# Group-norm chain between batches: work split between the vector and GpSimd engines, double-buffered logit matrix, bias written in place, rescheduled steps and semaphore counts

A Trainium2 kernel in raw Bass, reviewed for correctness before it was run.

## The reference

~~~python
import numpy as np
import jax
import jax.numpy as jnp
def _softmax(x, axis=-1):
    return jax.nn.softmax(x, axis=axis)
def _gelu(x):
    return jax.nn.gelu(x, approximate=True)
def _silu(x):
    return jax.nn.silu(x)
def _sigmoid(x):
    return jax.nn.sigmoid(x)
def _layernorm(x, axis=-1, eps=1e-5):
    m = jnp.mean(x, axis=axis, keepdims=True)
    v = jnp.var(x, axis=axis, keepdims=True)
    return (x - m) / jnp.sqrt(v + eps)
def _scatter_add(tgt, idx, src, axis=0):
    return tgt.at[idx].add(src)
def _segment_sum(src, seg, n):
    return jax.ops.segment_sum(src, seg, n)
kernel_name = 'mk_conv_preact_d1_conv_nhwc128_34a615'
def setup_inputs(seed: int = 0):
    np.random.seed(seed)
    _w = jnp.asarray
    def _rec_inputs():
        import jax
        import jax.numpy as jnp
        _gk = jax.random.key(seed)
        x = -1.904e-05 + 0.9999 * jax.random.normal(jax.random.fold_in(_gk, 1), (8, 200, 288, 128), jnp.float32)
        return x
    x = _rec_inputs()
    def _L0_conv_setup():
        import jax, jax.numpy as jnp
        import numpy as np
        B, N, L, D, K = (8, 200, 288, 128, 128)
        key = jax.random.key(seed)
        ks = jax.random.split(key, 6)
        s = 1.0 / np.sqrt(D)
        return {'X': jax.random.normal(ks[0], (B, N, L, D), dtype=jnp.float32), 'pattern': jax.random.normal(ks[1], (K, D), dtype=jnp.float32), 'Wq': jax.random.normal(ks[2], (D, D), dtype=jnp.float32) * s, 'bq': jax.random.normal(ks[3], (D,), dtype=jnp.float32) * s, 'Wk': jax.random.normal(ks[4], (D, D), dtype=jnp.float32) * s, 'bk': jax.random.normal(ks[5], (D,), dtype=jnp.float32) * s}
    _L0_conv_all = _L0_conv_setup()
    _L0_conv_in = {k: v for k, v in _L0_conv_all.items() if k in ('pattern', 'Wq', 'bq', 'Wk', 'bk', )}
    del _L0_conv_all
    return {
        "x": x,
        "L0_conv_pattern": _L0_conv_in["pattern"],
        "L0_conv_Wq": _L0_conv_in["Wq"],
        "L0_conv_bq": _L0_conv_in["bq"],
        "L0_conv_Wk": _L0_conv_in["Wk"],
        "L0_conv_bk": _L0_conv_in["bk"],
    }
def reference(x, L0_conv_pattern, L0_conv_Wq, L0_conv_bq, L0_conv_Wk, L0_conv_bk):
    import jax
    import jax.numpy as jnp
    def _L0_conv_ref(X, pattern, Wq, bq, Wk, bk):
        import jax, jax.numpy as jnp
        import numpy as np
        B, N, L, D, K = (8, 200, 288, 128, 128)
        pat_k = pattern @ Wk.T + bk
        qry = jnp.einsum('bnld,ed->bnle', X, Wq) + bq
        temperature = jnp.sqrt(jnp.asarray(D, dtype=X.dtype))
        weight = jnp.einsum('kd,bnld->bnlk', pat_k, qry) / temperature
        weight = jax.nn.softmax(weight, axis=3)
        w_X = jnp.einsum('bnlk,kd->bnld', weight, pattern)
        return w_X
    def _gn(v, G=32, eps=1e-5):
        B_, H_, W_, C_ = v.shape
        g = v.reshape(B_, H_, W_, G, C_ // G)
        m = jnp.mean(g, axis=(1, 2, 4), keepdims=True)
        s = jnp.var(g, axis=(1, 2, 4), keepdims=True)
        return ((g - m) / jnp.sqrt(s + eps)).reshape(v.shape)
    def _ln_c(v, eps=1e-6):
        m = jnp.mean(v, axis=-1, keepdims=True)
        s = jnp.var(v, axis=-1, keepdims=True)
        return (v - m) / jnp.sqrt(s + eps)
    def _ln_t(v, eps=1e-5):
        m = jnp.mean(v, axis=-1, keepdims=True)
        s = jnp.var(v, axis=-1, keepdims=True)
        return (v - m) / jnp.sqrt(s + eps)
    def _to_tokens(v):
        B_, H_, W_, C_ = v.shape
        return v.reshape(B_, H_ * W_, C_)
    def _from_tokens(t, like):
        return t.reshape(like.shape)
    x = x + _L0_conv_ref(_gn(x), L0_conv_pattern, L0_conv_Wq, L0_conv_bq, L0_conv_Wk, L0_conv_bk)
    return x
_drawn_inputs = setup_inputs
def setup_inputs(seed=0):
    import zlib
    import numpy as np
    out = dict(_drawn_inputs(seed))
    spreads = {}
    factors = {'L0_conv_bq': 4.64, 'L0_conv_bk': 8.0}
    for name, (base, spread) in spreads.items():
        noise = np.random.default_rng([zlib.crc32(name.encode()), seed]).standard_normal(out[name].shape)
        drawn = base * np.exp(spread * noise) if base else spread * noise
        out[name] = jnp.asarray(drawn.astype(out[name].dtype))
    for name, factor in factors.items():
        out[name] = (out[name] * factor).astype(out[name].dtype)
    return out
~~~

## The kernel before

This version passed the check below.

~~~python
from contextlib import ExitStack
import concourse.bass as bass
from concourse import mybir
ALU = mybir.AluOpType
ACT = mybir.ActivationFunctionType
F32 = mybir.dt.float32
AX_X = mybir.AxisListType.X
P = 128
TILES = 3
GROUP_CHUNK = 3
CHUNK_T = TILES * GROUP_CHUNK
CHUNKS = 10
BODY = GROUP_CHUNK * CHUNKS
SLAB_CHUNKS = 5
SLAB_T = CHUNK_T * SLAB_CHUNKS
SLAB_BUFS = 5
RESIDENT = 4
RES_CHUNKS = RESIDENT * SLAB_CHUNKS
RES_BODIES = RES_CHUNKS // CHUNKS
NG = 32
EPS = 1e-5
XBUFS = CHUNKS
REFILL_LAG = 9
RING = 3
BANKS = 2
LOWEST = -3.0e38
LEAD = 4
def program(nc, x, pattern, Wq, bq, Wk, bk, out):
    B, H, W_, C = x.shape
    K = pattern.shape[0]
    assert C == P and K == P
    tokens = H * W_
    batch_t = tokens // P
    batch_chunks = batch_t // CHUNK_T
    bodies = batch_chunks // CHUNKS
    slabs = batch_chunks // SLAB_CHUNKS
    assert batch_t == bodies * CHUNKS * CHUNK_T and slabs == 2 * SLAB_BUFS and RES_BODIES * CHUNKS == RES_CHUNKS
    assert tokens == P * batch_t
    all_bodies = B * bodies
    CW = C // NG
    W1 = C + 1
    inv_sqrt_d = float(C) ** -0.5
    half_count = SLAB_T * CW // 2
    means = slabs * 2
    x_chunks = x.rearrange("b h w c -> (b h w c)").rearrange("(n p f) -> n p f", p=P, f=CHUNK_T * C)
    out_chunks = out.rearrange("b h w c -> (b h w c)").rearrange("(n p f) -> n p f", p=P, f=CHUNK_T * C)
    with ExitStack() as ctx:
        def sb(name, shape, dt=F32):
            return ctx.enter_context(nc.sbuf_tensor(name, shape, dt))
        def sem(name):
            return ctx.enter_context(nc.semaphore(name))
        slab = sb("slab", [P, SLAB_BUFS, SLAB_CHUNKS, CHUNK_T * C])
        x_sb = sb("x_sb", [P, XBUFS, CHUNK_T * C])
        xT_sb = sb("xT_sb", [P, RING, TILES * P])
        shift_sb = sb("shift_sb", [P, RING, TILES * K])
        top = sb("top", [P, RING, TILES])
        prob_sb = sb("prob_sb", [P, RING, TILES * P])
        y_sb = sb("y_sb", [P, RING, TILES * C])
        rsum = sb("rsum", [P, RING, TILES])
        ident = sb("ident", [P, P])
        mean_w = sb("mean_w", [P, P])
        pat_aug = sb("pat_aug", [P, W1])
        Wq_sb = sb("Wq_sb", [P, C])
        Wk_sb = sb("Wk_sb", [P, C])
        bq_sb = sb("bq_sb", [P, 1])
        bk_sb = sb("bk_sb", [P, 1])
        WkT_sb = sb("WkT_sb", [P, P])
        patT_sb = sb("patT_sb", [P, P])
        patkT_sb = sb("patkT_sb", [P, K])
        A_sb = sb("A_sb", [P, K])
        bias_c = sb("bias_c", [P, K])
        M_sb = sb("M_sb", [P, K])
        bias_sb = sb("bias_sb", [P, K])
        M_next = sb("M_next", [P, K])
        bias_next = sb("bias_next", [P, K])
        stats = sb("stats", [P, NG, slabs, 6])
        mean_sum = sb("mean_sum", [P, NG])
        dev = sb("dev", [P, NG, means])
        dev2 = sb("dev2", [P, NG, means])
        spread = sb("spread", [P, NG, means])
        spread_sum = sb("spread_sum", [P, NG])
        by_channel = sb("by_channel", [P, 2, NG, CW])
        neg_mean = sb("neg_mean", [P, 1])
        var_eps = sb("var_eps", [P, 1])
        minus_half = sb("minus_half", [P, 1])
        rstd = sb("rstd", [P, 1])
        def banks(name):
            return ctx.enter_context(nc.psum_tensor(name, [P, BANKS, 512], F32))
        xT_ps = banks("xT_ps")
        logit_ps = banks("logit_ps")
        turn_ps = banks("turn_ps")
        mix_ps = banks("mix_ps")
        x_turned = sem("x_turned")
        x_cols = sem("x_cols")
        logits_ready = sem("logits_ready")
        maxed = sem("maxed")
        shifted = sem("shifted")
        logits_turned = sem("logits_turned")
        probs = sem("probs")
        mixed = sem("mixed")
        recips = sem("recips")
        scaled = sem("scaled")
        added = sem("added")
        per_group = [x_turned, x_cols, logits_ready, maxed, shifted, logits_turned,
                     probs, mixed, recips, scaled, added]
        x_loaded = [sem(f"x_loaded{i}") for i in range(XBUFS)]
        out_stored = [sem(f"out_stored{i}") for i in range(2)]
        slab_loaded = [sem(f"slab_loaded{i}") for i in range(SLAB_BUFS)]
        slab_used = sem("slab_used")
        consts_loaded = sem("consts_loaded")
        pool_const = sem("pool_const")
        vec_const = sem("vec_const")
        set_pe = sem("set_pe")
        set_dve = sem("set_dve")
        norm_pe = sem("norm_pe")
        norm_dve = sem("norm_dve")
        norm_pool = sem("norm_pool")
        block = ctx.enter_context(nc.Block())
        def done(g):
            return g + 1 + LEAD
        def work_chunk(a):
            return batch_chunks - RES_CHUNKS + a if a < RES_CHUNKS else a - RES_CHUNKS
        def x_place(a):
            if a < RES_CHUNKS:
                return slab[:, (slabs - RESIDENT + a // SLAB_CHUNKS) % SLAB_BUFS, a % SLAB_CHUNKS, :]
            return x_sb[:, a % XBUFS, :]
        def x_columns(it, k):
            cols = slice(k % GROUP_CHUNK * TILES * C, (k % GROUP_CHUNK + 1) * TILES * C)
            return x_place(first_chunk(it) + k // GROUP_CHUNK)[:, cols]
        def first_chunk(it):
            return it * CHUNKS if isinstance(it, int) and it < RES_BODIES else RES_CHUNKS
        def slab_landed(b, j):
            return (b * (slabs // SLAB_BUFS) + j // SLAB_BUFS + 1) * 16 * SLAB_CHUNKS
        def steps(n, first, count, stages):
            for k in range(first, first + count):
                for f, lag in stages:
                    if k >= lag:
                        f(n, k - lag)
        def drain_steps(n, stages):
            for k in range(BODY, BODY + max(lag for _, lag in stages)):
                for f, lag in stages:
                    if k - lag < BODY:
                        f(n, k - lag)
        def all_batches(eng, fill, unrolled, stages, drain_stages=None):
            def first_bodies(b, unrolled, ahead):
                for it in range(unrolled):
                    steps(b * bodies + it, fill, BODY, stages(b, it, ahead))
                if unrolled < bodies - 1:
                    with eng.Fori(unrolled, bodies - 1) as it:
                        steps(b * bodies + it, fill, BODY, stages(b, it, ahead))
            steps(0, 0, fill, stages(0, 0, False))
            with eng.Fori(0, B - 1) as b:
                first_bodies(b, unrolled, True)
                steps(b * bodies + (bodies - 1), fill, BODY, stages(b, bodies - 1, True))
            first_bodies(B - 1, min(unrolled, RES_BODIES), False)
            last = stages(B - 1, bodies - 1, False)
            steps(all_bodies - 1, fill, BODY - fill, last)
            drain_steps(all_bodies - 1, drain_stages or last)
        def tile(ap, buf, t, width=P, step=P):
            return ap[:, buf, t * step:t * step + width]
        NORM_PE, NORM_DVE = 3, 13
        MEAN_AT, MOMENTS_AT, BIAS_AT = 24, 26, 29
        RSTD_AT = 22
        SPARE = TILES * K
        @block.sync
        def _(sp):
            for dst, src in ((Wk_sb[:, :], Wk), (pat_aug[:, 0:C], pattern), (Wq_sb[:, :], Wq),
                             (bq_sb[:, :], bq.rearrange("(p a) -> p a", a=1)),
                             (bk_sb[:, :], bk.rearrange("(p a) -> p a", a=1))):
                sp.dma_start(dst, src).then_inc(consts_loaded, 16)
            def load_piece(b, j, i):
                sp.dma_start(slab[:, j % SLAB_BUFS, i, :],
                             x_chunks[b * batch_chunks + (j * SLAB_CHUNKS + i)]).then_inc(slab_loaded[j % SLAB_BUFS], 16)
            def load_slab(b, j):
                for i in range(SLAB_CHUNKS):
                    load_piece(b, j, i)
            def load_again(b, i):
                sp.dma_start(x_sb[:, i % XBUFS, :], x_chunks[b * batch_chunks + i]).then_inc(x_loaded[i % XBUFS], 16)
            for j in range(SLAB_BUFS):
                load_slab(0, j)
            for j in range(SLAB_BUFS, slabs):
                sp.wait_ge(slab_used, j - SLAB_BUFS + 1)
                load_slab(0, j)
            for i in range(XBUFS):
                load_again(0, i)
            sp.wait_ge(slab_used, SLAB_BUFS + 1)
            load_slab(1, 0)
            with_work = {2: (1, 5), 3: (1, 6), 4: (1, 7), 5: (1, 8), 6: (1, 9), 7: (2, 0)}
            def wait_stored(b, a):
                sp.wait_ge(out_stored[a % 2], (b * (batch_chunks // 2) + (a // 2 + 1)) * 16)
            def refill(b, a, ahead):
                if a < RES_CHUNKS:
                    if ahead:
                        load_piece(b + 1, 1 + a // SLAB_CHUNKS, a % SLAB_CHUNKS)
                else:
                    nxt = a - RES_CHUNKS + XBUFS
                    if nxt < batch_chunks - RES_CHUNKS:
                        load_again(b, nxt)
                    elif ahead:
                        load_again(b + 1, nxt - (batch_chunks - RES_CHUNKS))
            def batch(b, ahead):
                for a in range(batch_chunks):
                    sp.wait_ge(added, done(b * (bodies * BODY) + (a * GROUP_CHUNK + GROUP_CHUNK - 1)))
                    sp.dma_start(out_chunks[b * batch_chunks + work_chunk(a)],
                                 x_place(a)).then_inc(out_stored[a % 2], 16)
                    step, j = with_work.get(a // SLAB_CHUNKS, (B, 0))
                    if step <= ahead:
                        if a % SLAB_CHUNKS == 0:
                            sp.wait_ge(slab_used, (b + step) * slabs + (j - SLAB_BUFS + 1))
                        load_piece(b + step, j, a % SLAB_CHUNKS)
                    if a > 0:
                        wait_stored(b, a - 1)
                        refill(b, a - 1, ahead)
                wait_stored(b, batch_chunks - 1)
                refill(b, batch_chunks - 1, ahead)
            with sp.Fori(0, B - 2) as b:
                batch(b, 2)
            batch(B - 2, 1)
            batch(B - 1, 0)
        @block.gpsimd
        def _(pool):
            for s in per_group:
                pool.sem_inc(s, LEAD)
            pool.memset(ident[:, :], 0.0).then_inc(pool_const, 1)
            pool.memset(mean_w[:, :], 1.0 / (P * means)).then_inc(pool_const, 1)
            pool.memset(minus_half[:, :], -0.5).then_inc(pool_const, 1)
            pool.wait_ge(pool_const, 3)
            pool.affine_select(out=ident[:, :], in_=ident[:, :], compare_op=ALU.not_equal, fill=1.0,
                               base=0, pattern=[[-1, P]], channel_multiplier=1).then_inc(pool_const, 1)
            def inverse_std(b):
                pool.wait_ge(norm_dve, b * NORM_DVE + 9)
                pool.tensor_tensor(rstd[:, :], var_eps[:, :], minus_half[:, :], ALU.pow).then_inc(norm_pool, 1)
            def body(b, it, ahead):
                n = b * bodies + it
                for k in range(BODY):
                    if ahead and k == RSTD_AT:
                        inverse_std(b + 1)
                    pool.wait_ge(scaled, done(n * BODY + k))
                    pool.tensor_tensor(x_columns(it, k), x_columns(it, k), y_sb[:, k % RING, :],
                                       ALU.add).then_inc(added, 1)
            def batch(b, ahead):
                for it in range(RES_BODIES):
                    body(b, it, False)
                with pool.Fori(RES_BODIES, bodies - 1) as it:
                    body(b, it, False)
                body(b, bodies - 1, ahead)
            inverse_std(0)
            with pool.Fori(0, B - 1) as b:
                batch(b, True)
            batch(B - 1, False)
        @block.scalar
        def _(act):
            def evacuate_x(n, k):
                g = n * BODY + k
                act.wait_ge(x_turned, done(g))
                act.wait_ge(logits_ready, done(g - RING))
                act.activation(xT_sb[:, k % RING, :], xT_ps[:, k % BANKS, 0:TILES * P],
                               ACT.Copy).then_inc(x_cols, 1)
            def exponential(n, k):
                g = n * BODY + k
                act.wait_ge(logits_turned, done(g))
                act.wait_ge(mixed, done(g - RING))
                act.activation(prob_sb[:, k % RING, :], turn_ps[:, k % BANKS, 0:TILES * P],
                               ACT.Exp).then_inc(probs, 1)
            def scale(n, k):
                g = n * BODY + k
                act.wait_ge(recips, done(g))
                act.wait_ge(added, done(g - RING))
                for t in range(TILES):
                    last = act.activation(tile(y_sb, k % RING, t), tile(mix_ps, k % BANKS, t, C, W1),
                                          ACT.Copy, scale=rsum[:, k % RING, t:t + 1])
                last.then_inc(scaled, 1)
            stages = [(evacuate_x, 0), (scale, 4), (exponential, 2)]
            all_batches(act, 4, 0, lambda b, it, ahead: stages)
        @block.vector
        def _(dve):
            dve.memset(pat_aug[:, C:W1], 1.0).then_inc(vec_const, 1)
            dve.wait_ge(set_pe, 1)
            dve.tensor_copy(WkT_sb[:, :], xT_ps[:, 0, 0:P]).then_inc(set_dve, 1)
            dve.tensor_copy(patT_sb[:, :], xT_ps[:, 0, P:2 * P]).then_inc(set_dve, 1)
            dve.wait_ge(set_pe, 2)
            dve.tensor_scalar(patkT_sb[:, :], logit_ps[:, 0, 0:K], bk_sb[:, 0:1], None, ALU.add).then_inc(set_dve, 1)
            dve.wait_ge(set_pe, 3)
            dve.tensor_scalar(A_sb[:, :], turn_ps[:, 0, 0:K], inv_sqrt_d, None, ALU.mult).then_inc(set_dve, 1)
            dve.tensor_scalar(bias_c[:, :], turn_ps[:, 0, K:2 * K], inv_sqrt_d, None, ALU.mult).then_inc(set_dve, 1)
            def slab_stats(buf, j, group):
                view = slab[:, buf].rearrange("p i (t g e) -> p (i t) g e", g=NG, e=CW)
                return dve.bn_stats(stats[:, group, j, :], view[:, :, group, :])
            RECIP_LAG = 3
            def normalisation(b):
                step = [0]
                def link(ins):
                    step[0] += 1
                    ins.then_inc(norm_dve, 1)
                    dve.wait_ge(norm_dve, b * NORM_DVE + step[0])
                def by_channels(i, s):
                    link(dve.tensor_copy(by_channel[:, i], s[:, :].unsqueeze(2).broadcast_to((P, NG, CW))))
                part = stats[:, :, :, :].rearrange("p g s (h f) -> p g (s h) f", f=3)
                def sum_of_means():
                    dve.wait_ge(slab_used, (b + 1) * slabs)
                    link(dve.tensor_reduce(mean_sum[:, :], part[:, :, :, 1], AX_X, ALU.add))
                    by_channels(0, mean_sum)
                def deviations():
                    dve.wait_ge(norm_pe, b * NORM_PE + 1)
                    mean = logit_ps[:, MEAN_AT % BANKS, SPARE:SPARE + NG].unsqueeze(2).broadcast_to((P, NG, means))
                    link(dve.tensor_tensor(dev[:, :, :], part[:, :, :, 1], mean, ALU.subtract))
                def squares():
                    link(dve.tensor_tensor(dev2[:, :, :], dev[:, :, :], dev[:, :, :], ALU.mult))
                    link(dve.scalar_tensor_tensor(out=spread[:, :, :], in0=part[:, :, :, 2],
                                                  scalar=1.0 / half_count, in1=dev2[:, :, :],
                                                  op0=ALU.mult, op1=ALU.add))
                def sum_of_squares():
                    link(dve.tensor_reduce(spread_sum[:, :], spread[:, :, :], AX_X, ALU.add))
                    by_channels(1, spread_sum)
                def moments():
                    dve.wait_ge(norm_pe, b * NORM_PE + 2)
                    got = logit_ps[:, MOMENTS_AT % BANKS, SPARE:SPARE + 2]
                    link(dve.tensor_scalar(neg_mean[:, :], got[:, 0:1], -1.0, None, ALU.mult))
                    link(dve.tensor_scalar(var_eps[:, :], got[:, 1:2], EPS, None, ALU.add))
                def scale_rows():
                    dve.wait_ge(norm_pool, b + 1)
                    link(dve.tensor_scalar(M_next[:, :], A_sb[:, :], rstd[:, 0:1], None, ALU.mult))
                def bias():
                    dve.wait_ge(norm_pe, b * NORM_PE + 3)
                    link(dve.tensor_tensor(bias_next[:, :], logit_ps[:, BIAS_AT % BANKS, SPARE:SPARE + K],
                                           bias_c[:, :], ALU.add))
                def switch():
                    link(dve.tensor_copy(M_sb[:, :], M_next[:, :]))
                return {MEAN_AT - 1: [sum_of_means], MEAN_AT: [deviations, squares],
                        MOMENTS_AT - 1: [sum_of_squares], MOMENTS_AT: [moments], BIAS_AT - 1: [scale_rows],
                        BIAS_AT: [bias, switch]}
            def switch_bias(b):
                dve.tensor_copy(bias_sb[:, :], bias_next[:, :]).then_inc(norm_dve, 1)
                dve.wait_ge(norm_dve, (b + 1) * NORM_DVE)
            def shift(n, k, between=()):
                g = n * BODY + k
                dve.wait_ge(logits_ready, done(g))
                for f in between:
                    f()
                if k >= RECIP_LAG:
                    reciprocal(n, k - RECIP_LAG)
                for t in range(TILES):
                    own = tile(logit_ps, k % BANKS, t)
                    last = dve.tensor_tensor_reduce(own, own, bias_sb[:, :], 1.0, LOWEST, ALU.add, ALU.max,
                                                    top[:, k % RING, t:t + 1])
                last.then_inc(maxed, 1)
                dve.wait_ge(maxed, done(g))
                dve.wait_ge(logits_turned, done(g - RING))
                dve.tensor_tensor(shift_sb[:, k % RING, :].rearrange("p (t k) -> p t k", t=TILES),
                                  logit_ps[:, k % BANKS, 0:TILES * K].rearrange("p (t k) -> p t k", t=TILES),
                                  top[:, k % RING, :].unsqueeze(2).broadcast_to((P, TILES, K)),
                                  ALU.subtract).then_inc(shifted, 1)
            def reciprocal(n, k):
                g = n * BODY + k
                dve.wait_ge(mixed, done(g))
                dve.wait_ge(scaled, done(g - RING))
                sums = mix_ps[:, k % BANKS, 0:TILES * W1].rearrange("p (t c) -> p t c", t=TILES)[:, :, C]
                dve.reciprocal(rsum[:, k % RING, :], sums).then_inc(recips, 1)
            stats_at = [0] + [j * GROUP_CHUNK * SLAB_CHUNKS + REFILL_LAG for j in range(1, RESIDENT)]
            even_from = RESIDENT * GROUP_CHUNK * SLAB_CHUNKS + REFILL_LAG
            stats_end = (bodies - 1) * BODY + MEAN_AT - 1 - RECIP_LAG
            stats_at += [even_from + (stats_end - even_from) * i // (slabs - RESIDENT)
                         for i in range(slabs - RESIDENT + 1)]
            def stages(b, it, ahead):
                norm = normalisation(b + 1) if ahead and it == bodies - 1 else {}
                def statistics(_, k):
                    at = it * BODY + (k - RECIP_LAG)
                    if at >= stats_end:
                        return
                    j = max(i for i in range(slabs) if stats_at[i] <= at)
                    begin, span = stats_at[j], stats_at[j + 1] - stats_at[j]
                    if at == begin:
                        dve.wait_ge(slab_loaded[j % SLAB_BUFS], slab_landed(b + 1, j))
                    for group in range((at - begin) * NG // span, (at - begin + 1) * NG // span):
                        last = slab_stats(j % SLAB_BUFS, j, group)
                        if group == NG - 1:
                            last.then_inc(slab_used, 1)
                def shift_and_norm(n, k):
                    if norm and k == BODY:
                        switch_bias(b + 1)
                    shift(n, k, norm.get(k, ()))
                return [(shift_and_norm, 0)] + ([(statistics, 0)] if ahead else [])
            with dve.Fori(0, slabs // SLAB_BUFS) as h:
                for buf in range(SLAB_BUFS):
                    dve.wait_ge(slab_loaded[buf], 16 * SLAB_CHUNKS * (h + 1))
                    for group in range(NG):
                        last = slab_stats(buf, h * SLAB_BUFS + buf, group)
                    last.then_inc(slab_used, 1)
            for fs in normalisation(0).values():
                for f in fs:
                    f()
            switch_bias(0)
            all_batches(dve, RECIP_LAG, bodies - 1, stages, [(reciprocal, RECIP_LAG)])
        @block.tensor
        def _(pe):
            pe.wait_ge(consts_loaded, 16 * 5)
            pe.wait_ge(pool_const, 4)
            pe.wait_ge(vec_const, 1)
            pe.transpose(xT_ps[:, 0, 0:P], Wk_sb[:, :], ident[:, :])
            pe.transpose(xT_ps[:, 0, P:2 * P], pat_aug[:, 0:C], ident[:, :]).then_inc(set_pe, 1)
            pe.wait_ge(set_dve, 2)
            pe.matmul(logit_ps[:, 0, 0:K], WkT_sb[:, :], patT_sb[:, :], start=True, stop=True).then_inc(set_pe, 1)
            pe.wait_ge(set_dve, 3)
            pe.matmul(turn_ps[:, 0, 0:K], Wq_sb[:, :], patkT_sb[:, :], start=True, stop=True)
            pe.matmul(turn_ps[:, 0, K:2 * K], bq_sb[:, :].broadcast_to((P, P)), patkT_sb[:, :],
                      start=True, stop=True).then_inc(set_pe, 1)
            pe.wait_ge(set_dve, 5)
            def norm_product(b, k):
                if k == MEAN_AT:
                    pe.wait_ge(norm_dve, b * NORM_DVE + 1)
                    pe.matmul(logit_ps[:, k % BANKS, SPARE:SPARE + NG], mean_w[:, :], mean_sum[:, :],
                              start=True, stop=True).then_inc(norm_pe, 1)
                if k == MOMENTS_AT:
                    pe.wait_ge(norm_dve, b * NORM_DVE + 7)
                    for i in range(2):
                        last = pe.matmul(logit_ps[:, k % BANKS, SPARE + i:SPARE + i + 1],
                                         by_channel[:, i].rearrange("p g e -> p (g e)"),
                                         mean_w[:, 0:1], start=True, stop=True)
                    last.then_inc(norm_pe, 1)
                if k == BIAS_AT:
                    pe.wait_ge(norm_dve, b * NORM_DVE + 10)
                    pe.matmul(logit_ps[:, k % BANKS, SPARE:SPARE + K], neg_mean[:, :].broadcast_to((P, P)),
                              M_next[:, :], start=True, stop=True).then_inc(norm_pe, 1)
                if k == BODY:
                    pe.wait_ge(norm_dve, b * NORM_DVE + 12)
            def turn_x(n, k, b, it):
                if k >= BODY:
                    k_next, k = k, k - BODY
                    b, it = (b + 1, 0) if isinstance(it, int) and it == bodies - 1 else (b, it + 1)
                    g = n * BODY + k_next
                else:
                    g = n * BODY + k
                if first_chunk(it) == RES_CHUNKS and k % GROUP_CHUNK == 0:
                    pe.wait_ge(x_loaded[k // GROUP_CHUNK], (b * (bodies - RES_BODIES) + (it - (RES_BODIES - 1))) * 16)
                pe.wait_ge(x_cols, done(g - BANKS))
                x_now = x_columns(it, k)
                for t in range(TILES):
                    last = pe.transpose(tile(xT_ps, k % BANKS, t), x_now[:, t * C:(t + 1) * C], ident[:, :])
                last.then_inc(x_turned, 1)
            def logits(n, k, next_batch=None):
                g = n * BODY + k
                pe.wait_ge(x_cols, done(g))
                pe.wait_ge(shifted, done(g - BANKS))
                if next_batch is not None:
                    norm_product(next_batch, k)
                for t in range(TILES):
                    last = pe.matmul(tile(logit_ps, k % BANKS, t), tile(xT_sb, k % RING, t), M_sb[:, :],
                                     start=True, stop=True)
                last.then_inc(logits_ready, 1)
            def turn_logits(n, k):
                g = n * BODY + k
                pe.wait_ge(shifted, done(g))
                pe.wait_ge(probs, done(g - BANKS))
                for t in range(TILES):
                    last = pe.transpose(tile(turn_ps, k % BANKS, t), tile(shift_sb, k % RING, t), ident[:, :])
                last.then_inc(logits_turned, 1)
            def mix(n, k):
                g = n * BODY + k
                pe.wait_ge(probs, done(g))
                pe.wait_ge(scaled, done(g - BANKS))
                for t in range(TILES):
                    last = pe.matmul(tile(mix_ps, k % BANKS, t, W1, W1), tile(prob_sb, k % RING, t), pat_aug[:, :],
                                     start=True, stop=True)
                last.then_inc(mixed, 1)
            def stages(b, it, ahead):
                carried = b + 1 if ahead and isinstance(it, int) and it == bodies - 1 else None
                return [(lambda n, k: turn_x(n, k, b, it), 0), (lambda n, k: logits(n, k, carried), 1),
                        (turn_logits, 2), (mix, 3)]
            for k in (MEAN_AT, MOMENTS_AT, BIAS_AT, BODY):
                norm_product(0, k)
            all_batches(pe, 3, RES_BODIES, stages)
_INS = ['x', 'L0_conv_pattern', 'L0_conv_Wq', 'L0_conv_bq', 'L0_conv_Wk', 'L0_conv_bk']
_OUTS = [((8, 200, 288, 128), 'float32')]
def kernel(**inputs):
    import numpy as _np
    import concourse.bacc as _bacc
    from concourse import mybir as _mybir
    from concourse.bass_utils import run_bass_kernel_spmd as _run
    nc = _bacc.Bacc("TRN2", target_bir_lowering=False, num_devices=1)
    arrays, args = {}, []
    for name in _INS:
        a = _np.ascontiguousarray(inputs[name])
        arrays[f"in_{name}_dram"] = a
        args.append(nc.dram_tensor(f"in_{name}_dram", a.shape, _mybir.dt.from_np(a.dtype), kind="ExternalInput").ap())
    for i, (shape, dtype) in enumerate(_OUTS):
        dt = _mybir.dt.from_np(_np.dtype(dtype))
        args.append(nc.dram_tensor(f"out_{i}_dram", shape, dt, kind="ExternalOutput").ap())
    program(nc, *args)
    r = _run(nc, [arrays], core_ids=[0])
    got = tuple(r.results[0][f"out_{i}_dram"] for i in range(len(_OUTS)))
    return got[0]
~~~

## The change

The change shortens the normalisation chain that the vector engine runs inside the last body of each batch. Weighting the within-slab variances, squaring the deviations and summing both move to GpSimd. `M_sb` gets two slots chosen by batch parity, so the next matrix is written straight into the idle slot, and the bias product moves to group `BODY`, so `bias_sb` is written directly. The copies through `M_next` and `bias_next` disappear, and the `NORM_*` counts and step positions are adjusted to match.

~~~diff
--- before.py
+++ after.py
@@ -68,12 +68,10 @@
         patT_sb = sb("patT_sb", [P, P])
         patkT_sb = sb("patkT_sb", [P, K])
         A_sb = sb("A_sb", [P, K])
         bias_c = sb("bias_c", [P, K])
-        M_sb = sb("M_sb", [P, K])
+        M_sb = sb("M_sb", [P, 2, K])
         bias_sb = sb("bias_sb", [P, K])
-        M_next = sb("M_next", [P, K])
-        bias_next = sb("bias_next", [P, K])
         stats = sb("stats", [P, NG, slabs, 6])
         mean_sum = sb("mean_sum", [P, NG])
         dev = sb("dev", [P, NG, means])
         dev2 = sb("dev2", [P, NG, means])
@@ -82,8 +80,9 @@
         by_channel = sb("by_channel", [P, 2, NG, CW])
         neg_mean = sb("neg_mean", [P, 1])
         var_eps = sb("var_eps", [P, 1])
         minus_half = sb("minus_half", [P, 1])
+        part_weight = sb("part_weight", [P, NG])
         rstd = sb("rstd", [P, 1])
         def banks(name):
             return ctx.enter_context(nc.psum_tensor(name, [P, BANKS, 512], F32))
         xT_ps = banks("xT_ps")
@@ -128,8 +127,10 @@
             cols = slice(k % GROUP_CHUNK * TILES * C, (k % GROUP_CHUNK + 1) * TILES * C)
             return x_place(first_chunk(it) + k // GROUP_CHUNK)[:, cols]
         def first_chunk(it):
             return it * CHUNKS if isinstance(it, int) and it < RES_BODIES else RES_CHUNKS
+        def batch_at(b, it, k):
+            return b + 1 if k >= BODY and isinstance(it, int) and it == bodies - 1 else b
         def slab_landed(b, j):
             return (b * (slabs // SLAB_BUFS) + j // SLAB_BUFS + 1) * 16 * SLAB_CHUNKS
         def steps(n, first, count, stages):
             for k in range(first, first + count):
@@ -157,11 +158,10 @@
             steps(all_bodies - 1, fill, BODY - fill, last)
             drain_steps(all_bodies - 1, drain_stages or last)
         def tile(ap, buf, t, width=P, step=P):
             return ap[:, buf, t * step:t * step + width]
-        NORM_PE, NORM_DVE = 3, 13
-        MEAN_AT, MOMENTS_AT, BIAS_AT = 24, 26, 29
-        RSTD_AT = 22
+        NORM_PE, NORM_DVE, NORM_POOL = 3, 9, 4
+        MEAN_AT, MOMENTS_AT, BIAS_AT = 24, 27, BODY
         SPARE = TILES * K
         @block.sync
         def _(sp):
             for dst, src in ((Wk_sb[:, :], Wk), (pat_aug[:, 0:C], pattern), (Wq_sb[:, :], Wq),
@@ -220,22 +220,35 @@
         @block.gpsimd
         def _(pool):
             for s in per_group:
                 pool.sem_inc(s, LEAD)
+            pool.memset(part_weight[:, :], 1.0 / half_count).then_inc(pool_const, 1)
             pool.memset(ident[:, :], 0.0).then_inc(pool_const, 1)
             pool.memset(mean_w[:, :], 1.0 / (P * means)).then_inc(pool_const, 1)
             pool.memset(minus_half[:, :], -0.5).then_inc(pool_const, 1)
-            pool.wait_ge(pool_const, 3)
+            pool.wait_ge(pool_const, 4)
             pool.affine_select(out=ident[:, :], in_=ident[:, :], compare_op=ALU.not_equal, fill=1.0,
                                base=0, pattern=[[-1, P]], channel_multiplier=1).then_inc(pool_const, 1)
+            def own_variances(b):
+                pool.wait_ge(norm_dve, b * NORM_DVE + 1)
+                own = stats[:, :, :, :].rearrange("p g s (h f) -> p g (s h) f", f=3)[:, :, :, 2]
+                weight = part_weight[:, :].unsqueeze(2).broadcast_to((P, NG, means))
+                pool.tensor_tensor(spread[:, :, :], own, weight, ALU.mult).then_inc(norm_pool, 1)
+            def squares(b):
+                pool.wait_ge(norm_dve, b * NORM_DVE + 3)
+                pool.tensor_tensor(dev2[:, :, :], dev[:, :, :], dev[:, :, :], ALU.mult).then_inc(norm_pool, 1)
+            def both(b):
+                pool.wait_ge(norm_pool, b * NORM_POOL + 2)
+                pool.tensor_tensor(spread[:, :, :], spread[:, :, :], dev2[:, :, :], ALU.add).then_inc(norm_pool, 1)
             def inverse_std(b):
-                pool.wait_ge(norm_dve, b * NORM_DVE + 9)
+                pool.wait_ge(norm_dve, b * NORM_DVE + 7)
                 pool.tensor_tensor(rstd[:, :], var_eps[:, :], minus_half[:, :], ALU.pow).then_inc(norm_pool, 1)
+            norm = {MEAN_AT - 4: [own_variances], MEAN_AT - 3: [squares, both], MOMENTS_AT - 4: [inverse_std]}
             def body(b, it, ahead):
                 n = b * bodies + it
                 for k in range(BODY):
-                    if ahead and k == RSTD_AT:
-                        inverse_std(b + 1)
+                    for f in norm.get(k, ()) if ahead else ():
+                        f(b + 1)
                     pool.wait_ge(scaled, done(n * BODY + k))
                     pool.tensor_tensor(x_columns(it, k), x_columns(it, k), y_sb[:, k % RING, :],
                                        ALU.add).then_inc(added, 1)
             def batch(b, ahead):
@@ -243,9 +256,11 @@
                     body(b, it, False)
                 with pool.Fori(RES_BODIES, bodies - 1) as it:
                     body(b, it, False)
                 body(b, bodies - 1, ahead)
-            inverse_std(0)
+            for fs in norm.values():
+                for f in fs:
+                    f(0)
             with pool.Fori(0, B - 1) as b:
                 batch(b, True)
             batch(B - 1, False)
         @block.scalar
@@ -303,36 +318,26 @@
                 def deviations():
                     dve.wait_ge(norm_pe, b * NORM_PE + 1)
                     mean = logit_ps[:, MEAN_AT % BANKS, SPARE:SPARE + NG].unsqueeze(2).broadcast_to((P, NG, means))
                     link(dve.tensor_tensor(dev[:, :, :], part[:, :, :, 1], mean, ALU.subtract))
-                def squares():
-                    link(dve.tensor_tensor(dev2[:, :, :], dev[:, :, :], dev[:, :, :], ALU.mult))
-                    link(dve.scalar_tensor_tensor(out=spread[:, :, :], in0=part[:, :, :, 2],
-                                                  scalar=1.0 / half_count, in1=dev2[:, :, :],
-                                                  op0=ALU.mult, op1=ALU.add))
                 def sum_of_squares():
+                    dve.wait_ge(norm_pool, b * NORM_POOL + 3)
                     link(dve.tensor_reduce(spread_sum[:, :], spread[:, :, :], AX_X, ALU.add))
                     by_channels(1, spread_sum)
                 def moments():
                     dve.wait_ge(norm_pe, b * NORM_PE + 2)
                     got = logit_ps[:, MOMENTS_AT % BANKS, SPARE:SPARE + 2]
                     link(dve.tensor_scalar(neg_mean[:, :], got[:, 0:1], -1.0, None, ALU.mult))
                     link(dve.tensor_scalar(var_eps[:, :], got[:, 1:2], EPS, None, ALU.add))
                 def scale_rows():
-                    dve.wait_ge(norm_pool, b + 1)
-                    link(dve.tensor_scalar(M_next[:, :], A_sb[:, :], rstd[:, 0:1], None, ALU.mult))
+                    dve.wait_ge(norm_pool, (b + 1) * NORM_POOL)
+                    link(dve.tensor_scalar(M_sb[:, b % 2, :], A_sb[:, :], rstd[:, 0:1], None, ALU.mult))
                 def bias():
                     dve.wait_ge(norm_pe, b * NORM_PE + 3)
-                    link(dve.tensor_tensor(bias_next[:, :], logit_ps[:, BIAS_AT % BANKS, SPARE:SPARE + K],
+                    link(dve.tensor_tensor(bias_sb[:, :], logit_ps[:, BIAS_AT % BANKS, SPARE:SPARE + K],
                                            bias_c[:, :], ALU.add))
-                def switch():
-                    link(dve.tensor_copy(M_sb[:, :], M_next[:, :]))
-                return {MEAN_AT - 1: [sum_of_means], MEAN_AT: [deviations, squares],
-                        MOMENTS_AT - 1: [sum_of_squares], MOMENTS_AT: [moments], BIAS_AT - 1: [scale_rows],
-                        BIAS_AT: [bias, switch]}
-            def switch_bias(b):
-                dve.tensor_copy(bias_sb[:, :], bias_next[:, :]).then_inc(norm_dve, 1)
-                dve.wait_ge(norm_dve, (b + 1) * NORM_DVE)
+                return {MEAN_AT - 2: [sum_of_means], MEAN_AT: [deviations], MOMENTS_AT - 1: [sum_of_squares],
+                        MOMENTS_AT: [moments], BIAS_AT - 1: [scale_rows], BIAS_AT: [bias]}
             def shift(n, k, between=()):
                 g = n * BODY + k
                 dve.wait_ge(logits_ready, done(g))
                 for f in between:
@@ -357,9 +362,9 @@
                 sums = mix_ps[:, k % BANKS, 0:TILES * W1].rearrange("p (t c) -> p t c", t=TILES)[:, :, C]
                 dve.reciprocal(rsum[:, k % RING, :], sums).then_inc(recips, 1)
             stats_at = [0] + [j * GROUP_CHUNK * SLAB_CHUNKS + REFILL_LAG for j in range(1, RESIDENT)]
             even_from = RESIDENT * GROUP_CHUNK * SLAB_CHUNKS + REFILL_LAG
-            stats_end = (bodies - 1) * BODY + MEAN_AT - 1 - RECIP_LAG
+            stats_end = (bodies - 1) * BODY + MEAN_AT - 2 - RECIP_LAG
             stats_at += [even_from + (stats_end - even_from) * i // (slabs - RESIDENT)
                          for i in range(slabs - RESIDENT + 1)]
             def stages(b, it, ahead):
                 norm = normalisation(b + 1) if ahead and it == bodies - 1 else {}
@@ -375,10 +380,8 @@
                         last = slab_stats(j % SLAB_BUFS, j, group)
                         if group == NG - 1:
                             last.then_inc(slab_used, 1)
                 def shift_and_norm(n, k):
-                    if norm and k == BODY:
-                        switch_bias(b + 1)
                     shift(n, k, norm.get(k, ()))
                 return [(shift_and_norm, 0)] + ([(statistics, 0)] if ahead else [])
             with dve.Fori(0, slabs // SLAB_BUFS) as h:
                 for buf in range(SLAB_BUFS):
@@ -388,14 +391,13 @@
                     last.then_inc(slab_used, 1)
             for fs in normalisation(0).values():
                 for f in fs:
                     f()
-            switch_bias(0)
             all_batches(dve, RECIP_LAG, bodies - 1, stages, [(reciprocal, RECIP_LAG)])
         @block.tensor
         def _(pe):
             pe.wait_ge(consts_loaded, 16 * 5)
-            pe.wait_ge(pool_const, 4)
+            pe.wait_ge(pool_const, 5)
             pe.wait_ge(vec_const, 1)
             pe.transpose(xT_ps[:, 0, 0:P], Wk_sb[:, :], ident[:, :])
             pe.transpose(xT_ps[:, 0, P:2 * P], pat_aug[:, 0:C], ident[:, :]).then_inc(set_pe, 1)
             pe.wait_ge(set_dve, 2)
@@ -410,20 +412,18 @@
                     pe.wait_ge(norm_dve, b * NORM_DVE + 1)
                     pe.matmul(logit_ps[:, k % BANKS, SPARE:SPARE + NG], mean_w[:, :], mean_sum[:, :],
                               start=True, stop=True).then_inc(norm_pe, 1)
                 if k == MOMENTS_AT:
-                    pe.wait_ge(norm_dve, b * NORM_DVE + 7)
+                    pe.wait_ge(norm_dve, b * NORM_DVE + 5)
                     for i in range(2):
                         last = pe.matmul(logit_ps[:, k % BANKS, SPARE + i:SPARE + i + 1],
                                          by_channel[:, i].rearrange("p g e -> p (g e)"),
                                          mean_w[:, 0:1], start=True, stop=True)
                     last.then_inc(norm_pe, 1)
                 if k == BIAS_AT:
-                    pe.wait_ge(norm_dve, b * NORM_DVE + 10)
+                    pe.wait_ge(norm_dve, b * NORM_DVE + 8)
                     pe.matmul(logit_ps[:, k % BANKS, SPARE:SPARE + K], neg_mean[:, :].broadcast_to((P, P)),
-                              M_next[:, :], start=True, stop=True).then_inc(norm_pe, 1)
-                if k == BODY:
-                    pe.wait_ge(norm_dve, b * NORM_DVE + 12)
+                              M_sb[:, b % 2, :], start=True, stop=True).then_inc(norm_pe, 1)
             def turn_x(n, k, b, it):
                 if k >= BODY:
                     k_next, k = k, k - BODY
                     b, it = (b + 1, 0) if isinstance(it, int) and it == bodies - 1 else (b, it + 1)
@@ -436,16 +436,16 @@
                 x_now = x_columns(it, k)
                 for t in range(TILES):
                     last = pe.transpose(tile(xT_ps, k % BANKS, t), x_now[:, t * C:(t + 1) * C], ident[:, :])
                 last.then_inc(x_turned, 1)
-            def logits(n, k, next_batch=None):
+            def logits(n, k, b, next_batch=None):
                 g = n * BODY + k
                 pe.wait_ge(x_cols, done(g))
                 pe.wait_ge(shifted, done(g - BANKS))
                 if next_batch is not None:
                     norm_product(next_batch, k)
                 for t in range(TILES):
-                    last = pe.matmul(tile(logit_ps, k % BANKS, t), tile(xT_sb, k % RING, t), M_sb[:, :],
+                    last = pe.matmul(tile(logit_ps, k % BANKS, t), tile(xT_sb, k % RING, t), M_sb[:, b % 2, :],
                                      start=True, stop=True)
                 last.then_inc(logits_ready, 1)
             def turn_logits(n, k):
                 g = n * BODY + k
@@ -463,12 +463,13 @@
                                      start=True, stop=True)
                 last.then_inc(mixed, 1)
             def stages(b, it, ahead):
                 carried = b + 1 if ahead and isinstance(it, int) and it == bodies - 1 else None
-                return [(lambda n, k: turn_x(n, k, b, it), 0), (lambda n, k: logits(n, k, carried), 1),
+                return [(lambda n, k: turn_x(n, k, b, it), 0), (lambda n, k: logits(n, k, batch_at(b, it, k), carried), 1),
                         (turn_logits, 2), (mix, 3)]
-            for k in (MEAN_AT, MOMENTS_AT, BIAS_AT, BODY):
+            for k in (MEAN_AT, MOMENTS_AT, BIAS_AT):
                 norm_product(0, k)
+            pe.wait_ge(norm_dve, NORM_DVE)
             all_batches(pe, 3, RES_BODIES, stages)
 _INS = ['x', 'L0_conv_pattern', 'L0_conv_Wq', 'L0_conv_bq', 'L0_conv_Wk', 'L0_conv_bk']
 _OUTS = [((8, 200, 288, 128), 'float32')]
 def kernel(**inputs):
~~~

## The check

The check is the build for the chip, then a run in the instruction-level simulator with its race detector on. The run must end, and the outputs must be finite and agree with the reference within bounds. The ways it can end:

A. it passes
B. a data race: two accesses to the same memory (SBUF, PSUM or DRAM) that nothing orders, a PSUM bank conflict among them
C. a semaphore race: a wait that different increments can meet, or an increment or clear that is not ordered with a wait and can change what the wait sees
D. deadlock or hang: instructions wait on each other for ever, whether the build finds the cycle, the simulator stops, or the run times out
E. NaN or inf turns up in an output or on the way
F. wrong values: finite, but they differ from the reference by more than the check allows
G. a read of memory that was never written or still holds another tile's data, or an access out of bounds
H. the build refuses the kernel: no space, an operand or instruction that the hardware rules do not allow, or a check of the builder such as low-precision accumulation
I. the chip stops the program with an error

## The review, before the run

Sizes: 50 chunks and 5 bodies of 30 groups per batch, 10 slabs, `means` = 20, `half_count` = 90.

**Counts per batch.**
- Vector links: mean sum 1, by_channel 2, dev 3, spread sum 4, by_channel 5, neg_mean 6, var_eps 7, `M_sb` 8, bias 9. This matches `NORM_DVE` = 9.
- GpSimd: 1 to 4. PE: 1 to 3.
- PE waits for +1, +5 and +8, which are the last inputs of the mean, moments and bias products. `inverse_std` waits for +7, which is var_eps.
- `pool_const` now reaches 4 before `affine_select` and 5 after it. PE waits for 5, and the wait for 4 covers `part_weight`.

**stats, spread, dev, dev2.**
- `own_variances` waits for +1. That increment follows the vector engine's `slab_used` wait, so all `bn_stats` writes are ordered before the read.
- `squares` waits for +3. `both` waits for its own +2 before it reads `spread` and `dev2`.
- The vector engine reads `spread` only after `dve.wait_ge(norm_pool, b * NORM_POOL + 3)`. The same wait protects `stats` and `dev` from the next batch's writes.
- The next batch's `own_variances` needs +1 of that batch, which comes after the old reduction of `spread`.

**Statistics end.** `stats_end` = 120+24-2-3 = 139, so the last statistics run at step 21. The boundaries are 69, 80, 92, 104, 115, 127, 139, and each slab still covers 32 groups. `sum_of_means` is at step 22. Slab 9 is requested at chunks 30–34, after group 104 at the latest, well before position 127.

**M_sb.**
- Slot (b+1)%2 is written in shift 29 while PE still reads slot b%2.
- Its previous readers belong to batch b-1, far behind `logits_ready`.
- PE first reads the new slot at group 30, after +8.
- `batch_at` moves on only for k ≥ 30 of the static last body, so groups 30 and 31 use the new slot. A loop-variable `it` never takes that branch.
- The last batch's drain stays at k ≤ 29 and uses slot 1. Batch 0 uses slot 0.

**bias_sb.** The write sits between shift 29, whose reductions have completed through the `maxed` wait, and the reductions of shift 30. `link` waits for the write. The order is right for both batches.

**PSUM.**
- The mean product uses bank 0 at group 24, moments bank 1 at 27, bias bank 0 at 30. Each reader uses the same `*_AT % BANKS`.
- PE takes `shifted(g - BANKS)` before `norm_product`, and the next write to the bank waits for the reader's `shifted`.
- Columns 384–511 stay inside the 512.
- In the preamble, bank 0 is reused for the bias after +8. `pe.wait_ge(norm_dve, NORM_DVE)` holds the first logits until the bias has been read.
- Each matmul of these products is a start matmul. The Trainium skill's PSUM page says such a start clears written bits and leaves the data, so the logits sharing the bank do no harm.

**Deadlock.**
- GpSimd before add 20 waits for shift 22. Before add 21 it waits for shift 24, and before add 23 for shift 27.
- Stalled before add 21, `added(20)` still meets ScalarE's `added` wait for scale 23. Shift 24 needs `x_cols(24)`, `shifted(22)` and reciprocals up to 20, all reachable.
- Stalled before add 23, `added(22)` still meets ScalarE's `added` wait for scale 25. The moments of shift 27 need mixes only up to 24 and reciprocals only up to 23.
- In the other direction, shift 26 waits for `both`, which needs add 20, hence `recips(20)` from shift 23. Shift 29 waits for `inverse_std`, which needs add 22 and shift 27. There is no cycle.

**Space and numerics.** SBUF falls by 384 bytes per partition. Multiplying by 1/90 and adding dev² is the same formula as before, in fp32. `part_weight` and both `M_sb` slots are written before any read.

**Least trusted.** `M_sb[:, b % 2, :]` with a loop variable is the first register-held PE operand here and the first modulo of a loop value. The vector engine already writes `stats[:, group, j, :]` at a loop-dependent index, so dynamic addressing builds there. The register-held PE operand, the modulo and its range rest on the builder.

Chances: A 86, B 3, C 1, D 3, E 0.5, F 2, G 0.5, H 3.5, I 0.5.

Forecast: A

## The result

The version passed the check.

## An earlier try

An earlier version of this change failed with a data race:

~~~text
PsumBankConflict: PSUM bank conflict (core 0): PE WRITE(logit_ps) and the earlier DVE READ(logit_ps) both use PSUM bank 2, partitions 0-31, and nothing orders them: the earlier instruction is DVE instruction #335 and engine PE is only synchronized with DVE instructions through #334. Two engines may not access one 2048-byte PSUM bank within the same 32-partition quadrant at the same time, reads included and whether or not their bytes overlap (here partitions 0-127 on DVE and 0-127 on PE): the bank is one single-ported RAM per partition and the hardware does not arbitrate. On trn2 the NEFF runs to completion and NRT reports TRAINIUM_NC_ERROR_TYPE_PSUM_COLLISION (NRT_EXEC_COMPLETED_WITH_ERR, code 1004), a colliding read can return corrupted data and a colliding Activation or DVE write is mostly dropped; measured for every pairing of a PE write, an Activation read or write and a DVE read or write in one block, clean across quadrants and across banks. Order the two with a semaphore wait, or put them on different banks. (neuron-cc's scheduler fences such pairs, in a pass concourse does not run; Tile serializes the accesses to each PSUM bank.)
[cut]
~~~

From that version to this one:

~~~diff
--- before.py
+++ after.py
@@ -468,6 +468,7 @@
                         (turn_logits, 2), (mix, 3)]
             for k in (MEAN_AT, MOMENTS_AT, BIAS_AT):
                 norm_product(0, k)
+            pe.wait_ge(norm_dve, NORM_DVE)
             all_batches(pe, 3, RES_BODIES, stages)
 _INS = ['x', 'L0_conv_pattern', 'L0_conv_Wq', 'L0_conv_bq', 'L0_conv_Wk', 'L0_conv_bk']
 _OUTS = [((8, 200, 288, 128), 'float32')]
~~~

## Why

The earlier try decides the riskiest place, the reuse of `logit_ps` bank 0 between the preamble and the first group. That version lacked only `pe.wait_ge(norm_dve, NORM_DVE)` after the three preamble products, and it failed with a PSUM bank conflict.

In code order, the preamble ends with `norm_product(0, BIAS_AT)`. `BIAS_AT` is 30, so it writes bank index 0, columns 384 to 511, and the vector engine reads them in `bias()`. The next PE write to that bank is `logits` for group 0.

Its waits do not cover the read. `pe.wait_ge(shifted, done(g - BANKS))` asks for -2 + 1 + 4 = 3, and `pool.sem_inc(s, LEAD)` already gives 4. `x_cols` says nothing about the vector engine. PE knew only of `norm_dve` 8, from the wait before the bias product, while the read is link 9.

The message agrees. The vector engine issues 6 constant instructions, 10 × 32 = 320 `bn_stats` and 9 links, so, counting instructions from 1 without the waits, link 8 is #334 and link 9 is #335. PE was synchronised through #334. With two banks per tensor in declaration order, bank 2 is index 0 of `logit_ps`. Disjoint columns did not help, because the rule is per bank and quadrant.

Before the change, `if k == BODY:` with `pe.wait_ge(norm_dve, b * NORM_DVE + 12)` covered the bias read. That read, then in bank index 1 because `BIAS_AT` was 29, was link 11, so the wait for the matrix copy also protected its bank. Removing the copy removed the wait. The final line waits for all 9 links.

Later batches need no such wait. At group 30, PE writes the bias product and then that group's logits. The vector engine calls `bias()` only after `dve.wait_ge(logits_ready, done(g))`, so both writes are finished. The next PE write to bank 0 is group 32, which waits for `shifted` of group 30. This pairing depends on `BIAS_AT` having the parity of the group whose shift reads it.

`M_sb`: the new matrix goes to `M_sb[:, b % 2, :]` in shift 29, after that shift's `logits_ready` wait, so PE has finished the old batch's logits from the other slot. PE takes the new slot at group 30, after `norm_dve` +8. `batch_at` adds 1 only for `k >= BODY` in the static last body, so the carried groups 30 and 31 get the next batch's matrix. Had it returned `b` there, those groups would have used the old matrix with the new bias (not run).

`bias_sb`: the direct write stands after shift 29, whose reductions finished at its `maxed` wait, and before the reductions of shift 30. `link` waits for it. One step earlier it would have changed the bias under group 29 (not run).

GpSimd hand-offs: `own_variances` waits for link 1, `squares` for link 3, `both` for its own +2, and the vector reduction for `norm_pool` +3. That last wait also orders GpSimd's reads of `stats` and `dev` before their next writes. A `NORM_POOL` of 3 would have let later batches' waits pass early (not run).

Deadlock: shift 26 waits for `both`, which stands behind add 20. Add 20 needs the reciprocal made in shift 23. Shift 29 waits for `inverse_std`, which stands behind add 22 and needs shift 27. Each of these dependencies points backwards, and the run ended.

The evidence does not settle which other waits are necessary, since only one was left out, nor how much slack the step positions have.

## On a chip

The run shows ordering and values in the simulator and leaves open real timing and the chip's arithmetic, including the GpSimd `pow`, for which nothing is shown. The new two-input GpSimd operations can block against vector instructions on the shared SBUF port, which the Trainium skill's SBUF page describes as an exclusive lock, so whether the move saves time is also open.

## The review in hindsight

The forecast was right, and the step that mattered is in the PSUM part: "`pe.wait_ge(norm_dve, NORM_DVE)` holds the first logits until the bias has been read." The earlier try shows that this one line separates a pass from a bank conflict. The review reached it by following the bank past the end of the preamble, to the next engine that writes it.

The review did not say why the usual guard fails there. The `shifted` wait of group 0 asks for 3 and is met by the lead of 4 from the start. Working that number out would have shown that the added wait is necessary rather than cautious.

It gave the least trust to `M_sb[:, b % 2, :]` with a loop variable and left the modulo to the builder. The passing check, build and run together, closed that point. Its deadlock trace, with named adds, scales and shifts, fits a run that ended. Its remark that PE still reads the old slot while shift 29 writes the new one is wrong but harmless: `scale_rows` stands after the `logits_ready` wait of group 29, so those reads are finished.

## What to carry to other kernels

When a copy or a buffer switch is removed, list what its wait also ordered; here a wait for a matrix copy had been keeping PE off a PSUM bank that the vector engine was reading. Check the seam between a preamble and the steady loop separately, because semaphores given a head start can let the first trips through without any real consumer having run. Count PSUM sharing by bank and quadrant and not by columns, as the Trainium skill's PSUM page says and the earlier try's error confirms.
